# A change to a kernel

A Trainium2 kernel in Tile. Each change is traced through the code before it is run; then its result is given, and at the end why.

## The inputs

The reference program's inputs, by name, type and shape:

~~~text
x: float32 [1875, 256]
src: int32 [31875]
dst: int32 [31875]
edge_attr_32: float32 [31875, 32]
edge_type_8: int32 [31875]
edge_weight: float32 [31875]
L0_gnn_W1: float32 [4, 256, 256]
L0_gnn_b1: float32 [4, 256]
L0_gnn_W2: float32 [4, 256, 256]
L0_gnn_b2: float32 [4, 256]
L0_gnn_eW: float32 [4, 32, 256]
L0_gnn_eb: float32 [4, 256]
L0_gnn_eps: float32 [4]
L0_gnn_gamma: float32 [4, 256]
L0_gnn_beta: float32 [4, 256]
L0_ffn_attention_mask: float32 [8, 1, 1, 256]
L0_ffn_wr: float32 [256, 1]
L0_ffn_br: float32 [1]
L0_ffn_w1: float32 [256, 1024]
L0_ffn_b1: float32 [1024]
L0_ffn_w2: float32 [1024, 256]
L0_ffn_b2: float32 [256]
L1_gnn_W: float32 [8, 256, 256]
L1_gnn_attn_src: float32 [8, 32]
L1_gnn_attn_dst: float32 [8, 32]
L1_ffn_gate_w: float32 [256, 8]
L1_ffn_gate_b: float32 [8]
L1_ffn_w1: float32 [8, 256, 1024]
L1_ffn_b1: float32 [8, 1024]
L1_ffn_w2: float32 [8, 1024, 256]
L1_ffn_b2: float32 [8, 256]
L2_gnn_W1: float32 [256, 256]
L2_gnn_b1: float32 [256]
L2_gnn_W2: float32 [256, 256]
L2_gnn_b2: float32 [256]
L2_ffn_Wr: float32 [256, 8]
L2_ffn_br: float32 [8]
L2_ffn_ln_g: float32 [8, 256]
L2_ffn_ln_b: float32 [8, 256]
L2_ffn_W1: float32 [8, 256, 1024]
L2_ffn_b1: float32 [8, 1024]
L2_ffn_W2: float32 [8, 1024, 256]
L2_ffn_b2: float32 [8, 256]
L3_gnn_W: float32 [256, 256]
L3_gnn_b: float32 [256]
L3_ffn_gate_w: float32 [256, 16]
L3_ffn_gate_b: float32 [16]
L3_ffn_w1: float32 [16, 256, 512]
L3_ffn_b1: float32 [16, 512]
L3_ffn_w2: float32 [16, 512, 256]
L3_ffn_b2: float32 [16, 256]
L3_ffn_gamma: float32 [256]
L3_ffn_beta: float32 [256]
~~~

## The kernel

This version passes the check below. Parts that the changes do not touch are left out, as marked.

~~~python
from contextlib import ExitStack
import numpy as np
import concourse.bass as bass
import concourse.tile as tile
from concourse import mybir
from concourse._compat import with_exitstack
F32 = mybir.dt.float32
I32 = mybir.dt.int32
BF16 = mybir.dt.bfloat16
AF = mybir.ActivationFunctionType
ALU = mybir.AluOpType
AX = mybir.AxisListType
PSUM = bass.MemoryType.PSUM
DRAM = bass.MemoryType.DRAM
P = 128
N = 1875
NT = 15
NP = NT * P
E = 31875
ET = 250
EP = ET * P
D = 256
KD = D // P
ED = 32
# ... lines 25 to 28 left out
CW = CH * P
EG = 10
R, H, HD = 8, 8, 32
CAP = 293
LN_EPS = 1e-5
BIG = 1e30
FMAX = 3.4028234663852886e38
WT = 18
WLAST = 12
WIN = [WT] * (NT - 1) + [WLAST]
WCOL = sum(WIN)
WG = 7
GN = 16
GT = 3
NG = NP // GN
GP = P // GN
GCOL = NG * GT
SL = 256
# ... lines 47 to 50 left out
    return bass.AP(tensor=ap.tensor, offset=ap.offset, ap=[[0, P], [1, n]])
def by_tile(ap):
    return ap.rearrange("(t p) d -> p t d", p=P)
class Net:
    def __init__(self, ctx, tc, a, out):
        self.tc, self.nc, self.a, self.out = tc, tc.nc, a, out
        self.const = ctx.enter_context(tc.tile_pool(name="const", bufs=1))
        self.dram = ctx.enter_context(tc.tile_pool(name="dram", bufs=1, space=DRAM))
        self.groups = []
        self.constants()
    def constants(self):
# ... lines 62 to 71 left out
        nc.gpsimd.iota(jp, pattern=[[1, P]], base=0, channel_multiplier=-1,
                       allow_small_or_imprecise_dtypes=True)
        self.ident = const.tile([P, P], F32, name="ident")
        nc.vector.tensor_scalar(self.ident, jp, 0.0, None, op0=ALU.is_equal)
        self.before = const.tile([P, P], F32, name="before")
        nc.vector.tensor_scalar(self.before, jp, 0.0, None, op0=ALU.is_lt)
# ... lines 78 to 87 left out
        nc.gpsimd.iota(self.pcol, pattern=[[0, 1]], base=0, channel_multiplier=1,
                       allow_small_or_imprecise_dtypes=True)
        self.rank = const.tile([P, 16], F32, name="rank")
        nc.gpsimd.iota(self.rank, pattern=[[1, 16]], base=-100, channel_multiplier=0,
                       allow_small_or_imprecise_dtypes=True)
        self.steps = const.tile([P, 64], F32, name="steps")
        nc.gpsimd.iota(self.steps, pattern=[[1, 64]], base=0, channel_multiplier=0,
                       allow_small_or_imprecise_dtypes=True)
        self.token = const.tile([P, NT], F32, name="token")
        nc.gpsimd.iota(self.token, pattern=[[P, NT]], base=0, channel_multiplier=1,
                       allow_small_or_imprecise_dtypes=True)
# ... lines 99 to 111 left out
        self.deg = const.tile([P, NT], F32, name="deg")
    def plan(self):
# ... lines 114 to 117 left out
        with tc.tile_pool(name="pl", bufs=1) as sb, tc.tile_pool(
            name="plp", bufs=2, space=PSUM
        ) as ps:
# ... lines 121 to 126 left out
            rows = sb.tile([half, 2, 5, P], F32, name="rows")
# ... lines 128 to 156 left out
            st = sb.tile([1, NT + 3], F32, name="st")
            nc.vector.tensor_copy(st, tot[0:1, :])
            n = sb.tile([1, NT], F32, name="n")
            nc.vector.tensor_tensor(n[:, 0:NT - 1], st[:, 1:NT], st[:, 0:NT - 1], ALU.subtract)
            nc.vector.tensor_scalar(n[:, NT - 1:NT], st[:, NT - 1:NT], -1.0,
                                    float(E + P * (WT - WLAST)), op0=ALU.mult, op1=ALU.add)
            most = sb.tile([1, 5], F32, name="most")
            nc.vector.tensor_reduce(most[:, 0:1], n, AX.X, ALU.max)
            nc.vector.tensor_scalar(most[:, 0:1], most[:, 0:1], float(P * WT), None, op0=ALU.is_le)
            nc.vector.tensor_scalar(most[:, 1:4], st[:, NT:NT + 3], 0.5, None, op0=ALU.is_lt)
# ... lines 167 to 169 left out
            nc.vector.tensor_scalar(self.starts[:, 0:NT - 1], st[:, 0:NT - 1], float(EP - P * WT),
                                    None, op0=ALU.min)
            nc.vector.tensor_scalar(self.starts[:, NT - 1:NT], st[:, NT - 1:NT],
                                    float(EP - P * WLAST), None, op0=ALU.min)
    def windows(self):
        nc, tc, a = self.nc, self.tc, self.a
        one = self.wpool
        i32 = {n: one.tile([P, WCOL], I32, name=f"w_{n}") for n in ("src", "tsrc")}
        self.wsrc, self.wtsrc = i32["src"], i32["tsrc"]
        self.wdst = one.tile([P, WCOL], F32, name="w_dst")
        self.wtype = one.tile([P, WCOL], F32, name="w_type")
        self.wwt = one.tile([P, WCOL], F32, name="w_wt")
        self.wfirst = one.tile([P, WCOL], F32, name="w_first")
        self.wlast = one.tile([P, WCOL], F32, name="w_last")
        self.iota = one.tile([P, P], F32, name="iota")
        nc.gpsimd.iota(self.iota, pattern=[[1, P]], base=0, channel_multiplier=0,
                       allow_small_or_imprecise_dtypes=True)
        with tc.tile_pool(name="wn", bufs=1) as sb, tc.tile_pool(
            name="wnp", bufs=3, space=PSUM
        ) as ps:
            first = sb.tile([P, NT, WT], F32, name="firstnode")
            nc.gpsimd.iota(first, pattern=[[P, NT], [0, WT]], base=0, channel_multiplier=0,
                           allow_small_or_imprecise_dtypes=True)
            first = first.rearrange("p t j -> p (t j)")
            groups = [list(range(g, min(g + WG, NT))) for g in range(0, NT, WG)]
            starts = []
            for t in range(NT):
                starts.append(nc.values_load(
                    self.starts[0:1, t:t + 1], engines=[mybir.EngineType.SP], min_val=0,
                    max_val=EP - P * WIN[t],
                    skip_runtime_bounds_check_because="counts of edges, held to the range"))
            for ts in groups:
                n = sum(WIN[t] for t in ts)
                c0 = ts[0] * WT
                w = sb.tile([n, 7, P], F32, name=f"rows{ts[0]}")
                for t in ts:
                    r = (t - ts[0]) * WT
                    nc.sync.dma_start(
                        w[r:r + WIN[t], 0:5, :],
                        self.lin[:, bass.ds(starts[t], P * WIN[t])].rearrange(
# ... lines 210 to 215 left out
                cs = slice(c0, c0 + n)
                for i, out in enumerate((self.wsrc, self.wtsrc, self.wdst, self.wtype, self.wwt,
                                         self.wfirst, self.wlast)):
                    pt = ps.tile([P, n], F32, name="wcol")
                    nc.tensor.transpose(pt, w[:, i, :], self.ident[:n, :n])
                    if i == 2:
                        nc.vector.tensor_tensor(out[:, cs], pt, first[:, cs], ALU.subtract)
# ... lines 223 to 226 left out
    def group_rows(self, one, sb, ps):
        nc = self.nc
        self.grow = one.tile([P, GCOL], F32, name="g_row")
        self.gcol = one.tile([P, GCOL], F32, name="g_col")
        self.gwt = one.tile([P, GCOL], F32, name="g_wt")
        less = sb.tile([P, NT, GP], F32, name="g_less")
        for j in range(GP):
            lt = sb.tile([P, WCOL], F32, name="g_lt", bufs=2)
            nc.vector.tensor_scalar(lt, self.wdst, float(j * GN), None, op0=ALU.is_lt)
            n = (NT - 1) * WT
            nc.vector.tensor_reduce(less[:, :NT - 1, j:j + 1],
                                    lt[:, :n].rearrange("p (t j) -> p t j", j=WT), AX.X, ALU.add)
            nc.vector.tensor_reduce(less[:, NT - 1, j:j + 1], lt[:, n:], AX.X, ALU.add)
        pc = ps.tile([P, 2, GN * NT], F32, name="padj").rearrange("p i n -> p (i n)")[:, :NG]
        nc.tensor.matmul(pc, self.ones, less.rearrange("p t g -> p (t g)"), start=True, stop=True)
        at = sb.tile([1, NT, GP], F32, name="g_at")
        nc.vector.tensor_copy(at, self.starts[0:1, 0:NT, None].to_broadcast([1, NT, GP]))
        nc.vector.tensor_tensor(at, at, pc[0:1, :].rearrange("p (t g) -> p t g", g=GP), ALU.add)
        start = one.tile([1, NG], I32, name="g_start")
        nc.vector.tensor_scalar(start, at.rearrange("p t g -> p (t g)"), float(EP - GT * P), None,
                                op0=ALU.min)
        self.grows = []
        step = NG // 3
        n = step * GT
        for q in range(3):
            w = one.tile([n, 3, P], F32, name=f"g_rows{q}")
            for g in range(step):
                v = nc.values_load(start[0:1, q * step + g:q * step + g + 1],
                                   engines=[mybir.EngineType.SP], min_val=0, max_val=EP - GT * P,
                                   skip_runtime_bounds_check_because="counts of edges, held to the range")
                self.later(nc.sync.dma_start(
                    w[g * GT:(g + 1) * GT, :, :],
                    self.lin[0:5:2, bass.ds(v, GT * P)].rearrange("i (u p) -> u i p", p=P)))
            self.grows.append(w)
    def group_columns(self, q, sb, ps):
        nc = self.nc
        n = NG // 3 * GT
        w = self.grows[q]
        first = sb.tile([P, NG // 3, GT], F32, name="g_first")
        self.later(nc.gpsimd.iota(first, pattern=[[GN, NG // 3], [0, GT]], base=q * GN * (NG // 3),
                                  channel_multiplier=0, allow_small_or_imprecise_dtypes=True))
        cs = slice(q * n, (q + 1) * n)
        src = sb.tile([P, n], I32, name="g_src")
        high = sb.tile([P, n], I32, name="g_high")
        highf = sb.tile([P, n], F32, name="g_highf")
        for i in range(3):
            pt = ps.tile([P, 2, GN * NT], F32, name="padj").rearrange("p i n -> p (i n)")[:, :n]
            nc.tensor.transpose(pt, w[:, i, :], self.ident[:n, :n])
            if i == 0:
                nc.vector.tensor_copy(src, pt)
                nc.vector.tensor_scalar(high, src, P.bit_length() - 1, None,
                                        op0=ALU.logical_shift_right)
                nc.vector.tensor_copy(highf, high)
                nc.vector.scalar_tensor_tensor(self.grow[:, cs], highf, -float(P), pt,
                                               op0=ALU.mult, op1=ALU.add)
            elif i == 1:
                nc.vector.tensor_tensor(self.gcol[:, cs], pt, first.rearrange("p g u -> p (g u)"),
                                        ALU.subtract)
                nc.vector.scalar_tensor_tensor(self.gcol[:, cs], self.gcol[:, cs], float(NT),
# ... lines 286 to 312 stand in the diff
        for t in range(NT):
            v = self.a["edge_attr_32"][:, bass.ds(starts[t], P * WIN[t])].rearrange(
                "d (j p) -> d j p", p=P)
            for i in range(4):
                k = -(-(WIN[t] - i) // 4)
                nc.sync.dma_start(self.attr[i * ED:(i + 1) * ED, t, 0:k, :], v[:, i:WIN[t]:4, :])
    def fast(self):
        with self.tc.tile_pool(name="win", bufs=1) as self.wpool:
            self.fast_layer0_gnn()
            self.layer0_ffn()
            self.fast_layer1_gnn()
            self.layer1_ffn()
            self.degrees()
            self.fast_layer2_gnn()
            self.layer2_ffn()
            self.fast_layer3_gnn()
            self.layer3_ffn()
        self.store()
    def slow(self):
        self.first_edges()
        self.prepare_experts()
        self.layer0_gnn()
        self.layer0_ffn()
        self.layer1_gnn()
        self.layer1_ffn()
        self.layer2_gnn()
        self.layer2_ffn()
# ... lines 340 to 346 left out
    def member(self, out, c, weighted=False):
        nc = self.nc
        if weighted:
            nc.vector.tensor_scalar(out, self.iota, self.wdst[:, c:c + 1], self.wwt[:, c:c + 1],
                                    op0=ALU.is_equal, op1=ALU.mult)
        else:
            nc.vector.tensor_scalar(out, self.iota, self.wdst[:, c:c + 1], None, op0=ALU.is_equal)
    def norm_rows(self, out, x, sb):
        nc = self.nc
        st = sb.tile([P, 6], F32, name="n_st")
        mv = sb.tile([P, 2], F32, name="n_mv")
        nc.vector.bn_stats(st, x)
        nc.vector.bn_aggr(mv, st)
        ve = sb.tile([P, 1], F32, name="n_ve")
        nc.vector.tensor_scalar(ve, mv[:, 1:2], LN_EPS, None, op0=ALU.add)
        rs = sb.tile([P, 1], F32, name="n_rs")
        self.rsqrt(rs, ve, sb)
        nc.vector.tensor_scalar(out, x, mv[:, 0:1], rs, op0=ALU.subtract, op1=ALU.mult)
    def turned(self, out, x, ps, tag="mm"):
        nc = self.nc
        t = ps.tile([P, KD, P], F32, name=tag)
        for c in range(KD):
            nc.tensor.transpose(t[:, c, :], x[:, c * P:(c + 1) * P], self.ident)
        nc.scalar.copy(out, t)
    def fast_layer0_gnn(self):
        nc, tc, a = self.nc, self.tc, self.a
        with ExitStack() as ctx:
            one = ctx.enter_context(tc.tile_pool(name="q1", bufs=1))
            wp = ctx.enter_context(tc.tile_pool(name="qw", bufs=2))
            y = one.tile([P, NT, D], F32, name="y")
            self.adj = self.dram.tile([NT, P, NT, P], F32, name="adj")
            self.wide = one.tile([P, GN * NT], F32, name="wide")
            nc.gpsimd.iota(self.wide, pattern=[[1, GN * NT]], base=0, channel_multiplier=0,
                           allow_small_or_imprecise_dtypes=True)
            h = one.tile([P, NT, D], F32, name="hres")
            tables = [self.dram.tile([NP, D], F32, name=f"qt{l}") for l in range(4)]
            ebs = []
            for l in range(4):
                ebs.append(self.vector_row(one, a["L0_gnn_eb"][l], f"eb{l}"))
            with tc.tile_pool(name="qn", bufs=1) as sb:
                self.layernorm(y, self.x, sb)
                t0 = sb.tile([P, NT, D], F32, name="tab0")
                nc.vector.tensor_tensor(t0, y, ebs[0][:, None, :].to_broadcast([P, NT, D]),
                                        ALU.add)
                nc.sync.dma_start(by_tile(tables[0]), t0)
            starts = self.windows()
            w = self.gine_weights(0, wp)
# ... lines 394 to 401 stand in the diff
                "mm": ctx.enter_context(tc.tile_pool(name="qx", bufs=1, space=PSUM)),
                "ad": ctx.enter_context(tc.tile_pool(name="qd", bufs=1, space=PSUM)),
                "st": ctx.enter_context(tc.tile_pool(name="qt", bufs=1)),
# ... lines 405 to 418 stand in the diff
        w = {
            "w1": self.weight(wp, a["L0_gnn_W1"][l], "w1"),
            "w2": self.weight(wp, a["L0_gnn_W2"][l], "w2"),
            "b1": self.vector_col(wp, a["L0_gnn_b1"][l], D, "b1"),
            "b2": self.vector_row(wp, a["L0_gnn_b2"][l], "b2"),
            "eps": self.vector_row(wp, a["L0_gnn_eps"][l:l + 1], "eps", 1),
            "gam": self.vector_row(wp, a["L0_gnn_gamma"][nxt], "gam"),
            "bet": self.vector_row(wp, a["L0_gnn_beta"][nxt], "bet"),
        }
        nc.vector.tensor_scalar(w["eps"], w["eps"], 1.0, None, op0=ALU.add)
        ew = wp.tile([P, D], F32, name="ew")
        for i in range(4):
# ... lines 431 to 515 stand in the diff
        width = D + H
        table = self.dram.tile([R * NP, width], F32, name="rq_h")
        with ExitStack() as ctx:
            keep = ctx.enter_context(tc.tile_pool(name="rq0", bufs=1))
            adst = keep.tile([P, NT, R, H], F32, name="adst")
            with ExitStack() as c2:
                one = c2.enter_context(tc.tile_pool(name="rq1", bufs=1))
                sb = c2.enter_context(tc.tile_pool(name="rq2", bufs=2))
                ps = c2.enter_context(tc.tile_pool(name="rqp", bufs=2, space=PSUM))
                att = one.tile([P, KD, 2 * H], F32, name="att")
                nc.vector.memset(att, 0.0)
                for i, n in enumerate(("L1_gnn_attn_src", "L1_gnn_attn_dst")):
                    for h in range(H):
                        q = (h % 4) * HD
                        nc.sync.dma_start(att[q:q + HD, h // 4, i * H + h:i * H + h + 1],
                                          a[n][h:h + 1, :].rearrange("o d -> d o"))
                xl = one.tile([P, NT, D], F32, name="xl")
                self.layernorm(xl, self.x, one)
                xT = one.tile([P, KD, NP], F32, name="xT")
                self.transposed(xT, xl, ps)
                for r in range(R):
# ... lines 537 to 540 left out
                    for c in range(KD):
                        pa = ps.tile([P, 2 * H], F32, name="pa")
                        for kc in range(KD):
                            nc.tensor.matmul(pa, w[:, kc, c * P:(c + 1) * P], att[:, kc, :],
                                             start=kc == 0, stop=kc == KD - 1)
                        nc.vector.tensor_copy(wx[:, c, D:], pa)
                    hr = sb.tile([P, NT, width], F32, name="hr")
                    for t in range(NT):
# ... lines 549 to 552 left out
                        nc.scalar.copy(hr[:, t, :], p[:, :width])
                        nc.vector.tensor_copy(adst[:, t, r, :], p[:, width:])
                    nc.sync.dma_start(by_tile(table[r * NP:(r + 1) * NP, :]), hr)
            with ExitStack() as c2:
                one = c2.enter_context(tc.tile_pool(name="rq3", bufs=1))
                hot = one.tile([P, WCOL, R], F32, name="typehot")
                nc.vector.tensor_tensor(
                    hot, self.iota[:, None, :R].to_broadcast([P, WCOL, R]),
                    self.wtype[:, :, None].to_broadcast([P, WCOL, R]), ALU.is_equal)
# ... lines 562 to 567 left out
                pools = {
                    "g": c2.enter_context(tc.tile_pool(name="rqg", bufs=4)),
                    "k": c2.enter_context(tc.tile_pool(name="rqk", bufs=3)),
                    "s": c2.enter_context(tc.tile_pool(name="rqs", bufs=2)),
                    "o": c2.enter_context(tc.tile_pool(name="rqo", bufs=1)),
                    "b": c2.enter_context(tc.tile_pool(name="rqb", bufs=2)),
                    "pt": c2.enter_context(tc.tile_pool(name="rqt", bufs=2, space=PSUM)),
                    "pz": c2.enter_context(tc.tile_pool(name="rqz", bufs=2, space=PSUM)),
                    "pm": c2.enter_context(tc.tile_pool(name="rqm", bufs=1, space=PSUM)),
                    "pa": c2.enter_context(tc.tile_pool(name="rqa", bufs=2, space=PSUM)),
                }
                stage = {}
                for t in range(NT + 2):
# ... lines 581 to 584 left out
                    if 0 <= t - 2 < NT:
                        self.attention_sums(stage.pop(t - 2), pools)
                    if 0 <= t - 1 < NT:
                        self.attention_weights(stage[t - 1], pools)
    def in_three(self, out, x, rest):
        nc = self.nc
        nc.scalar.copy(out[0], x)
        nc.vector.tensor_tensor(rest[0], x, out[0], ALU.subtract)
        nc.scalar.copy(out[1], rest[0])
        nc.vector.tensor_tensor(rest[1], rest[0], out[1], ALU.subtract)
        nc.scalar.copy(out[2], rest[1])
    def attention_edges(self, t, table, ad3, hot, pools):
        nc = self.nc
        n = WIN[t]
        c0 = t * WT
        sb = pools["b"]
        g = pools["g"].tile([P, n, D + H], F32, name="g")
        for j in range(n):
            self.gather(g[:, j, :], table, self.wtsrc[:, c0 + j:c0 + j + 1])
        s16 = pools["k"].tile([P, n, P], BF16, name="s16")
        nc.vector.tensor_tensor(s16, self.iota[:, None, :].to_broadcast([P, n, P]),
                                self.wdst[:, c0:c0 + n, None].to_broadcast([P, n, P]), ALU.is_equal)
        row = pools["o"].tile([P, n * P], F32, name="dstrow")
        nc.sync.dma_start(row, self.lin[2:3, bass.ds(self.wstarts[t], n * P)].to_broadcast([P, n * P]))
        sT = pools["s"].tile([P, n, P], BF16, name="sT")
        nc.vector.tensor_scalar(sT.rearrange("p j e -> p (j e)"), row, self.token[:, t:t + 1], None,
                                op0=ALU.is_equal)
        z = pools["o"].tile([P, n, R * H], F32, name="z")
        for j0 in range(0, n, 8):
            k = min(8, n - j0)
            pz = pools["pz"].tile([P, k, R * H], F32, name="pz")
            for j in range(k):
                for i in range(3):
                    nc.tensor.matmul(pz[:, j, :], sT[:, j0 + j, :], ad3[:, i, t, :], start=i == 0,
                                     stop=i == 2)
            nc.vector.tensor_tensor(
                z[:, j0:j0 + k, :].rearrange("p j (r h) -> p (j r) h", h=H),
                pz.rearrange("p j (r h) -> p (j r) h", h=H),
                hot[:, c0 + j0:c0 + j0 + k, :].rearrange("p j r -> p (j r)")[:, :, None]
                .to_broadcast([P, k * R, H]), ALU.mult)
# ... lines 625 to 627 left out
        for j0 in range(0, n, 16):
# ... lines 629 to 631 left out
            nc.scalar.copy(fb, self.wfirst[:, c0 + j0:c0 + j0 + k, None].to_broadcast([P, k, H]))
            pt = pools["pt"].tile([P, P], F32, name="pt")
            nc.tensor.transpose(pt[:q], fb.rearrange("p j h -> p (j h)"), self.ident)
# ... lines 635 to 643 left out
        sb, ps = pools["b"], pools["pt"]
# ... lines 645 to 669 left out
        sb = pools["b"]
# ... lines 671 to 697 left out
    def attention_sums(self, a, pools):
# ... lines 699 to 701 left out
        sb = pools["b"]
        acc = pools["pa"].tile([P, D + H], F32, name="acc")
# ... lines 704 to 713 left out
    def adjacency_tiles(self, pool):
        out = []
        for t in range(NT):
            at = pool.tile([P, NT, P], F32, name=f"adj{t}")
# ... lines 718 to 722 left out
    def fast_gcn(self, pre, x, adj, wb, done):
        nc, tc = self.nc, self.tc
        with ExitStack() as ctx:
# ... lines 726 to 738 left out
            for t in range(NT):
                acc = ps.tile([P, D], F32, name="acc")
# ... lines 741 to 749 left out
    def fast_layer2_gnn(self):
        nc, tc, a = self.nc, self.tc, self.a
        with tc.tile_pool(name="q2a", bufs=1) as ap, tc.tile_pool(name="q2", bufs=1) as one:
            ws = [self.gcn_weights(one, i, a[f"L2_gnn_W{i}"], a[f"L2_gnn_b{i}"]) for i in (1, 2)]
            adj = self.adjacency_tiles(ap)
# ... lines 755 to 771 left out
    def fast_layer3_gnn(self):
        nc, tc, a = self.nc, self.tc, self.a
        with tc.tile_pool(name="q3a", bufs=1) as ap, tc.tile_pool(name="q3", bufs=1) as one:
            ws = self.gcn_weights(one, 3, a["L3_gnn_W"], a["L3_gnn_b"])
            adj = self.adjacency_tiles(ap)
# ... lines 777 to 785 left out
    def first_edges(self):
        nc = self.nc
        self.put = self.const.tile([P, ET], I32, name="put")
        with self.tc.tile_pool(name="fe", bufs=3) as sb, self.tc.tile_pool(
            name="fep", bufs=3, space=PSUM
        ) as ps, self.tc.tile_pool(name="fe1", bufs=1) as one:
# ... lines 792 to 798 left out
            later = one.tile([P, ET], F32, name="later")
# ... lines 800 to 810 left out
    def gather(self, out, table, at):
        self.nc.gpsimd.indirect_dma_start(
            out=out, out_offset=None, in_=table,
            in_offset=bass.IndirectOffsetOnAxis(ap=at, axis=0))
# ... lines 815 to 837 left out
    def tables(self, name, width):
# ... lines 839 to 845 left out
    def rsqrt(self, out, v, sb):
        nc = self.nc
        shape = list(v.shape)
        sd = sb.tile(shape, F32, name="rs_sd")
        nc.scalar.activation(sd, v, AF.Sqrt)
        r = sb.tile(shape, F32, name="rs_r")
        nc.vector.reciprocal(r, sd)
        q = sb.tile(shape, F32, name="rs_q")
        nc.vector.tensor_tensor(q, r, r, ALU.mult)
        nc.vector.tensor_tensor(q, q, v, ALU.mult)
        nc.vector.tensor_scalar(q, q, -0.5, 1.5, op0=ALU.mult, op1=ALU.add)
        nc.vector.tensor_tensor(out, r, q, ALU.mult)
    def layernorm(self, out, x, sb):
        nc = self.nc
        st = sb.tile([P, NT, 6], F32, name="ln_st")
        mv = sb.tile([P, NT, 2], F32, name="ln_mv")
# ... lines 862 to 864 left out
        ve = sb.tile([P, NT], F32, name="ln_ve")
        nc.vector.tensor_scalar(ve, mv[:, :, 1], LN_EPS, None, op0=ALU.add)
        rs = sb.tile([P, NT], F32, name="ln_rs")
# ... lines 868 to 875 left out
    def transposed(self, out, x, ps, rows=NP):
# ... lines 877 to 889 left out
    def vector_row(self, sb, ap, name, n=D):
# ... lines 891 to 902 left out
    def added_up(self, out, tabs, sb, width, first=None):
# ... lines 904 to 911 left out
    def gine(self, l, y, out, skip):
        nc, tc, a = self.nc, self.tc, self.a
        width = D + 1 if l == 0 else D
# ... lines 915 to 917 left out
        with ExitStack() as ctx:
            one = ctx.enter_context(tc.tile_pool(name=f"gi{l}", bufs=1))
            ea = ctx.enter_context(tc.tile_pool(name=f"gea{l}", bufs=2))
# ... lines 921 to 923 left out
            ew = one.tile([ED + 1, D], F32, name="ew")
            nc.sync.dma_start(ew[0:ED, :], a["L0_gnn_eW"][l])
            nc.sync.dma_start(ew[ED:ED + 1, :], a["L0_gnn_eb"][l:l + 1, :])
            for k in range(ET):
                if k % EG == 0:
                    at = ea.tile([ED + 1, EG * P], F32, name="at")
# ... lines 930 to 942 left out
        with ExitStack() as ctx:
# ... lines 944 to 946 left out
            w1 = self.weight(one, a["L0_gnn_W1"][l], "w1")
            w2 = self.weight(one, a["L0_gnn_W2"][l], "w2")
            b1 = self.vector_col(one, a["L0_gnn_b1"][l], D, "b1")
            b2 = self.vector_row(one, a["L0_gnn_b2"][l], "b2")
            eps = self.vector_row(one, a["L0_gnn_eps"][l:l + 1], "eps", 1)
# ... lines 952 to 960 left out
            uT = one.tile([P, KD, NP], F32, name="uT")
            for c in range(NCH):
                for m in range(KD):
                    p1 = ps.tile([P, CW], F32, name="p1")
# ... lines 965 to 968 left out
                    nc.scalar.activation(uT[:, m, c * CW:(c + 1) * CW], p1, AF.Relu,
                                         bias=b1[:, m:m + 1])
            for t in range(NT):
                p2 = ps.tile([P, D], F32, name="p2")
# ... lines 973 to 979 left out
    def spread(self, k, m, width, tabs, sb, ps, weighted=False):
        nc = self.nc
        t = self.dst_row(k, ps)
        s = sb.tile([P, P], F32, name="same")
        col = self.dstf[:, k:k + 1]
# ... lines 985 to 988 left out
        po = ps.tile([P, width], F32, name="sums")
# ... lines 990 to 995 left out
        with tc.tile_pool(name="l0", bufs=1) as one:
# ... lines 997 to 1013 left out
    def ffn_block(self, pools, xT, w1, w2, b1, fc, act, chunk, done):
        nc = self.nc
        sb, ps, po = pools
        cols = slice(chunk * CW, (chunk + 1) * CW)
        hT = sb.tile([P, fc, CW], F32, name="hidT")
        for m in range(fc):
            p1 = ps.tile([P, CW], F32, name="hid")
# ... lines 1021 to 1024 left out
        for i in range(CH):
            p2 = po.tile([P, D], F32, name="out")
# ... lines 1027 to 1050 left out
    def first_max(self, hot, top, v, sb):
# ... lines 1052 to 1058 left out
        at = sb.tile([P, NT], F32, name="fm_at")
# ... lines 1060 to 1083 left out
    def layer0_ffn(self):
        nc, tc, a = self.nc, self.tc, self.a
        keep = N // 2 - 1
        with ExitStack() as ctx:
# ... lines 1088 to 1091 left out
            w1 = self.weight(one, a["L0_ffn_w1"], "w1")
            w2 = self.weight(one, a["L0_ffn_w2"], "w2")
            b1 = self.vector_col(one, a["L0_ffn_b1"], 4 * D, "b1")
            b2 = self.vector_row(one, a["L0_ffn_b2"], "b2")
            br = self.vector_row(one, a["L0_ffn_br"], "br", 1)
            wr = self.weight(one, a["L0_ffn_wr"], "wr")
            hid = ctx.enter_context(tc.tile_pool(name="f0h", bufs=2))
            with tc.tile_pool(name="f0a", bufs=1) as sb, tc.tile_pool(
                name="f0p", bufs=2, space=PSUM
            ) as ps:
# ... lines 1102 to 1105 left out
                row = sb.tile([P, NP], F32, name="row")
# ... lines 1107 to 1117 left out
                at = sb.tile([P, N], F32, name="at")
# ... lines 1119 to 1139 left out
            def done(t, p):
# ... lines 1141 to 1147 left out
    def layer1_ffn(self):
# ... lines 1149 to 1153 left out
        with ExitStack() as ctx:
            one = ctx.enter_context(tc.tile_pool(name="f1", bufs=1))
            gate = one.tile([P, NT], F32, name="gate")
            slot = one.tile([P, NT], I32, name="slot")
# ... lines 1158 to 1271 left out
        self.later(nc.gpsimd.iota(own, pattern=[[P, n], [0, 2]], base=2 * NP, channel_multiplier=1,
                                  allow_small_or_imprecise_dtypes=True))
        nc.vector.memset(own[:, :, 0:1], 0.0)
        slots = self.dram.tile([n * P + 2 * P, D + 2], F32, name=f"{name}_slots")
        to = by_tile(slots[0:n * P, :])
# ... lines 1277 to 1294 left out
        tiles = most_tiles(en)
        shape = [P, NT, en]
        both = sb.tile(shape, F32, name="both")
# ... lines 1298 to 1302 left out
        total = ps.tile(shape, F32, name="total")
# ... lines 1304 to 1331 left out
        at = sb.tile(shape, F32, name="at")
# ... lines 1333 to 1359 left out
    def few_experts(self, pre, act, en, f, expert, filled, slots, outs, small, acc, w1n, w2n,
# ... lines 1361 to 1365 left out
        with ExitStack() as ctx:
# ... lines 1367 to 1370 left out
            po = ctx.enter_context(tc.tile_pool(name=f"{pre}r", bufs=3, space=PSUM))
# ... lines 1372 to 1377 left out
                w1 = wp.tile([P, KD, f], F32, name="w1")
# ... lines 1379 to 1382 left out
                w2 = wp.tile([P, fc, D], F32, name="w2")
# ... lines 1384 to 1417 left out
                    s = sb.tile([P, 2, D], F32, name="sum", bufs=6)
# ... lines 1419 to 1424 left out
        b2 = sb.tile([en, D], F32, name="b2")
# ... lines 1426 to 1434 left out
    def prepare_experts(self):
        self.room1 = self.slot_rows1()
        with self.tc.tile_pool(name="pe", bufs=1) as sb:
            self.room2 = self.slot_rows("f2", R, sb)
            self.room3 = self.slot_rows("f3", 16, sb)
            self.small2 = self.small_columns("f2", R, [("L2_ffn_b1", 4 * D), ("L2_ffn_ln_g", D),
                                                       ("L2_ffn_ln_b", D)], sb)
            self.small3 = self.small_columns("f3", 16, [("L3_ffn_b1", 2 * D)], sb)
# ... lines 1443 to 1446 left out
            rows = one.tile([P, NT, 2, D + 2], F32, name="rows")
# ... lines 1448 to 1483 left out
            rows = one.tile([P, NT, 2, D + 2], F32, name="rows")
# ... lines 1485 to 1521 left out
        width = D + H
        ha = self.dram.tile([R * NP, D], F32, name="rg_h")
        at = self.dram.tile([R * NP, 2 * H], F32, name="rg_a")
        am = self.dram.tile([NP, H], F32, name="rg_m")
        maxs = self.tables("rg_mx", H)
        sums = self.tables("rg_s", width)
# ... lines 1528 to 1547 left out
                    pa = ps.tile([P, 2 * H], F32, name="pa")
# ... lines 1549 to 1621 left out
        row = ps.tile([P, H, P], F32, name="srow")
# ... lines 1623 to 1636 left out
        with self.tc.tile_pool(name="dg", bufs=1) as sb:
# ... lines 1638 to 1682 left out
        with tc.tile_pool(name="g2", bufs=1) as one:
# ... lines 1684 to 1694 left out
        with tc.tile_pool(name="g3", bufs=1) as one:
# ... lines 1696 to 1715 left out
    def edges(v):
        v = np.asarray(v)
        return np.ascontiguousarray(v.reshape(ET, P).T)
    a = {k: np.ascontiguousarray(v) for k, v in inputs.items()}
    a.pop("L0_ffn_attention_mask")
    more = EP - E
# ... lines 1722 to 1744 left out
~~~

## The check

Each version is built for the chip and then run in the instruction-level simulator with its race detector on. The run must end, and the outputs must be finite and agree with the reference within bounds. A version can fail by a data race, a semaphore race, a deadlock, NaN or inf, wrong values, a read of memory that it has not written, or a refusal by the build. The simulator fills memory that was never written with NaN and refuses most reads of bytes that still belong to an earlier tile. Tile gives a tile its slot at its first write; tiles of one tag take their slots in the order in which the code first writes them, while other ready work may be reordered; a deadlock over slots is found when the kernel is built.

## Change 1, to the kernel above

~~~diff
--- before.py
+++ after.py
@@ -286,27 +286,33 @@
                                                highf, op0=ALU.mult, op1=ALU.add)
             else:
                 nc.vector.tensor_copy(self.gwt[:, cs], pt)
-    def adjacency(self, pair, pools):
-        nc = self.nc
-        t, q = divmod(2 * pair, GP)
-        if q == 0:
-            self.adj_stage = pools["st"].tile([P, NT, P], F32, name="adj")
-        pa = pools["ad"].tile([P, 2, GN * NT], F32, name="padj")
-        for i in range(2):
-            for u in range(GT):
-                c = (2 * pair + i) * GT + u
-                row = pools["r"].tile([P, P], F32, name="row")
-                nc.vector.tensor_scalar(row, self.iota, self.grow[:, c:c + 1], None,
-                                        op0=ALU.is_equal)
-                col = pools["c"].tile([P, GN * NT], F32, name="col")
-                nc.vector.tensor_scalar(col, self.wide, self.gcol[:, c:c + 1], self.gwt[:, c:c + 1],
-                                        op0=ALU.is_equal, op1=ALU.mult)
-                nc.tensor.matmul(pa[:, i, :], row, col, start=u == 0, stop=u == GT - 1)
-        nc.scalar.copy(
-            self.adj_stage[:, :, q * GN:(q + 2) * GN].rearrange("p a (i n) -> p i n a", i=2),
-            pa.rearrange("p i (n a) -> p i n a", a=NT))
-        if q == GP - 2:
-            nc.sync.dma_start(self.adj[t], self.adj_stage)
+    def adjacency(self, pools):
+        nc, pin = self.nc, self.later
+        for pair in range(NG // 2):
+            t, q = divmod(2 * pair, GP)
+            if q == 0:
+                self.adj_stage = pools["st"].tile([P, NT, P], F32, name="adj")
+            pa = pools["ad"].tile([P, 2, GN * NT], F32, name="padj")
+            for i in range(2):
+                for u in range(GT):
+                    c = (2 * pair + i) * GT + u
+                    row = pools["r"].tile([P, P], F32, name="row")
+                    pin(nc.vector.tensor_scalar(row, self.iota, self.grow[:, c:c + 1], None,
+                                                op0=ALU.is_equal))
+                    col = pools["c"].tile([P, GN * NT], F32, name="col")
+                    pin(nc.vector.tensor_scalar(col, self.wide, self.gcol[:, c:c + 1],
+                                                self.gwt[:, c:c + 1], op0=ALU.is_equal,
+                                                op1=ALU.mult))
+                    yield "rows"
+                    pin(nc.tensor.matmul(pa[:, i, :], row, col, start=u == 0, stop=u == GT - 1))
+                    if u < GT - 1 or i == 0:
+                        yield "sum"
+            pin(nc.scalar.copy(
+                self.adj_stage[:, :, q * GN:(q + 2) * GN].rearrange("p a (i n) -> p i n a", i=2),
+                pa.rearrange("p i (n a) -> p i n a", a=NT)))
+            if q == GP - 2:
+                nc.sync.dma_start(self.adj[t], self.adj_stage)
+            yield "pair"
     def window_attrs(self, one, starts):
         nc = self.nc
         self.attr = one.tile([P, NT, -(-WT // 4), P], F32, name="w_attr")
@@ -394,8 +400,8 @@
             pools = {
                 "g": ctx.enter_context(tc.tile_pool(name="qg", bufs=10)),
                 "m": ctx.enter_context(tc.tile_pool(name="qm", bufs=4)),
-                "s": ctx.enter_context(tc.tile_pool(name="qs", bufs=18)),
-                "r": ctx.enter_context(tc.tile_pool(name="qr", bufs=6)),
+                "s": ctx.enter_context(tc.tile_pool(name="qs", bufs=6)),
+                "r": ctx.enter_context(tc.tile_pool(name="qr", bufs=4)),
                 "e": ctx.enter_context(tc.tile_pool(name="qe", bufs=2)),
                 "pe": ctx.enter_context(tc.tile_pool(name="qp", bufs=1, space=PSUM)),
                 "pa": ctx.enter_context(tc.tile_pool(name="qa", bufs=2, space=PSUM)),
@@ -405,14 +411,10 @@
                 "c": ctx.enter_context(tc.tile_pool(name="qc", bufs=4)),
             }
             self.window_attrs(one, starts)
-            self.pairs = 0
             with tc.tile_pool(name="gc", bufs=1) as sb:
                 self.group_rows(one, sb, pools["ad"])
             pools["gc"] = ctx.enter_context(tc.tile_pool(name="gk", bufs=1))
-            for l in range(4):
-                self.fast_gine(l, y, h, tables, ebs, w, pools)
-                if l < 3:
-                    w = self.gine_weights(l + 1, wp)
+            self.fast_gine(y, h, tables, ebs, w, wp, pools)
     def gine_weights(self, l, wp):
         nc, a = self.nc, self.a
         nxt = (l + 1) % 4
@@ -431,85 +433,158 @@
             nc.sync.dma_start(ew[i * ED:(i + 1) * ED, :], a["L0_gnn_eW"][l])
         w["ew"] = ew
         return w
-    def fast_gine(self, l, y, h, tables, ebs, w, pools):
-        nc = self.nc
-        width = D + 1 if l == 0 else D
-        ew = w["ew"]
-        for t in range(NT):
-            if l == 1 and t == 3:
-                self.prepare_experts()
+    def fast_gine(self, y, h, tables, ebs, w, wp, pools):
+        nc, pin = self.nc, self.later
+        AHEAD, GATHERS = 4, 8
+        items = []
+        for l in range(4):
+            for t in range(NT):
+                for u in range(0, WIN[t], 8):
+                    n = min(8, WIN[t] - u)
+                    if n == 8:
+                        js = [(u + i, u + i + 4) for i in range(4)]
+                    else:
+                        js = [(u + i, u + i + 1) for i in range(0, n, 2)]
+                    items += [(l, t, j) for j in js]
+        total = len(items)
+        ws = {0: w}
+        gs, pes, ms, ss, accs = {}, {}, {}, {}, {}
+        def gather(q):
+            l, t, js = items[q]
+            gs[q] = pools["g"].tile([P, 2, D], F32, name="g")
+            for v, j in enumerate(js):
+                self.gather(gs[q][:, v, :], tables[l], self.wsrc[:, t * WT + j:t * WT + j + 1])
+        def edges(q):
+            l, t, js = items[q]
+            pes[q] = pools["pe"].tile([P, 2, D], F32, name=f"pe{q % 4}")
+            for v, j in enumerate(js):
+                i = j % 4
+                pin(nc.tensor.matmul(pes[q][:, v, :], self.attr[i * ED:(i + 1) * ED, t, j // 4, :],
+                                     ws[l]["ew"][i * ED:(i + 1) * ED, :], start=True, stop=True))
+        def members(q):
+            l, t, js = items[q]
+            c, step = t * WT + js[0], js[1] - js[0]
+            ss[q] = pools["s"].tile([P, 2, P], F32, name="s")
+            pin(nc.vector.tensor_tensor(
+                ss[q], self.iota[:, None, :].to_broadcast([P, 2, P]),
+                self.wdst[:, c:c + step + 1:step, None].to_broadcast([P, 2, P]), ALU.is_equal))
+        def messages(q):
+            l, t, js = items[q]
+            g = gs.pop(q)
+            m = pools["m"].tile([P, 2, D + 1 if l == 0 else D], F32, name="m")
+            pin(nc.vector.tensor_tensor(g, g, pes.pop(q), ALU.add))
+            pin(nc.scalar.activation(m[:, :, :D], g, AF.Relu))
+            if l == 0:
+                c, step = t * WT + js[0], js[1] - js[0]
+                pin(nc.scalar.copy(m[:, :, D:], self.wwt[:, c:c + step + 1:step, None]))
+            ms[q] = m
+        def sums(q):
+            l, t, js = items[q]
+            if js[0] == 0:
+                accs[t] = pools["pa"].tile([P, D + 1 if l == 0 else D], F32, name="acc")
+            m, s = ms.pop(q), ss.pop(q)
+            last = q + 1 == total or items[q + 1][1] != t
+            for v in range(2):
+                pin(nc.tensor.matmul(accs[t], s[:, v, :], m[:, v, :], start=js[v] == 0,
+                                     stop=last and v == 1))
+            return last
+        adj = self.adjacency(pools)
+        state = {"g": 0, "units": 0, "at": "pair"}
+        def advance():
+            state["at"] = next(adj, None)
+            state["units"] += 1
+        def gathers(to, layer):
+            while state["g"] < min(to, total) and items[state["g"]][0] <= layer:
+                gather(state["g"])
+                state["g"] += 1
+        gathers(GATHERS, 0)
+        for q in range(AHEAD):
+            edges(q)
+        members(0)
+        messages(0)
+        node = None
+        for q, (l, t, js) in enumerate(items):
             slot = l * NT + t
-            if slot in (5, 10, 15):
-                self.group_columns(slot // 5 - 1, pools["gc"], pools["ad"])
-            while self.pairs * (4 * NT - 9) < (slot - 8) * (NG // 2):
-                self.adjacency(self.pairs, pools)
-                self.pairs += 1
-            acc = pools["pa"].tile([P, width], F32, name="acc")
-            done = 0
-            for u in range(0, WIN[t], 8):
-                tiles = list(range(u, min(u + 8, WIN[t])))
-                pes, gs = {}, {}
-                for j in tiles:
-                    i, v = j % 4, (j - u) // 4
-                    if v == 0:
-                        gs[i] = pools["g"].tile([P, 2, D], F32, name="g")
-                        pes[i] = pools["pe"].tile([P, 2, D], F32, name=f"pe{i}")
-                    self.gather(gs[i][:, v, :], tables[l], self.wsrc[:, t * WT + j:t * WT + j + 1])
-                    nc.tensor.matmul(pes[i][:, v, :], self.attr[i * ED:(i + 1) * ED, t, j // 4, :],
-                                     ew[i * ED:(i + 1) * ED, :], start=True, stop=True)
-                for i in sorted(gs):
-                    js = [j for j in tiles if j % 4 == i]
-                    k = len(js)
-                    m = pools["m"].tile([P, 2, width], F32, name="m")
-                    nc.vector.tensor_tensor(gs[i][:, :k, :], gs[i][:, :k, :], pes[i][:, :k, :],
-                                            ALU.add)
-                    nc.scalar.activation(m[:, :k, :D], gs[i][:, :k, :], AF.Relu)
-                    if l == 0:
-                        c = t * WT + js[0]
-                        nc.vector.tensor_copy(m[:, :k, D:], self.wwt[:, c:c + 4 * k - 3:4, None])
-                    for v, j in enumerate(js):
-                        c = t * WT + j
-                        s = pools["s"].tile([P, P], F32, name="s")
-                        self.member(s, c)
-                        nc.tensor.matmul(acc, s, m[:, v, :], start=done == 0,
-                                         stop=done == WIN[t] - 1)
-                        done += 1
-            self.fast_gine_node(l, t, acc, y, h, tables, ebs, w, pools)
+            if js[0] == 0:
+                if t == 2 and l < 3:
+                    ws[l + 1] = self.gine_weights(l + 1, wp)
+                if slot == NT + 3:
+                    self.prepare_experts()
+                if slot in (5, 10, 15):
+                    while state["at"] != "pair":
+                        advance()
+                    self.group_columns(slot // 5 - 1, pools["gc"], pools["ad"])
+            if q + AHEAD < total:
+                edges(q + AHEAD)
+            end = sums(q)
+            if end and t == NT - 1:
+                for _ in self.fast_gine_node(l, t, accs.pop(t), y, h, tables, ebs, ws[l], pools):
+                    pass
+            elif node is not None:
+                node = next(node, None) and node
+            if end and t < NT - 1:
+                node = self.fast_gine_node(l, t, accs.pop(t), y, h, tables, ebs, ws[l], pools)
+                next(node)
+            gathers(q + 1 + GATHERS, l if not (end and t == NT - 1) else l + 1)
+            while state["units"] * (total - 110) < (q - 90) * 2 * NG * GT and state["at"]:
+                advance()
+            if q + 1 < total:
+                members(q + 1)
+                messages(q + 1)
+        while state["at"]:
+            advance()
     def fast_gine_node(self, l, t, acc, y, h, tables, ebs, w, pools):
-        nc = self.nc
+        nc, pin = self.nc, self.later
         sb, ps = pools["e"], pools["mm"]
+        yield True
         if l == 0:
-            nc.vector.tensor_scalar(self.deg[:, t:t + 1], acc[:, D:D + 1], 1.0, None, op0=ALU.add)
+            pin(nc.vector.tensor_scalar(self.deg[:, t:t + 1], acc[:, D:D + 1], 1.0, None,
+                                        op0=ALU.add))
         z = sb.tile([P, D], F32, name="z")
-        nc.vector.scalar_tensor_tensor(z, y[:, t, :], w["eps"], acc[:, :D], op0=ALU.mult,
-                                       op1=ALU.add)
+        pin(nc.vector.scalar_tensor_tensor(z, y[:, t, :], w["eps"], acc[:, :D], op0=ALU.mult,
+                                           op1=ALU.add))
         zT = sb.tile([P, KD, P], F32, name="zT")
-        self.turned(zT, z, ps)
+        pz = ps.tile([P, KD, P], F32, name="mm")
+        for c in range(KD):
+            pin(nc.tensor.transpose(pz[:, c, :], z[:, c * P:(c + 1) * P], self.ident))
+        pin(nc.scalar.copy(zT, pz))
+        if l:
+            skip = sb.tile([P, D], F32, name="skip")
+            pin(nc.vector.tensor_tensor(skip, h[:, t, :], w["b2"], ALU.add))
+        yield True
         p1 = ps.tile([P, KD, P], F32, name="mm")
         uT = sb.tile([P, KD, P], F32, name="uT")
         for m in range(KD):
             for kc in range(KD):
-                nc.tensor.matmul(p1[:, m, :], w["w1"][:, kc, m * P:(m + 1) * P], zT[:, kc, :],
-                                 start=kc == 0, stop=kc == KD - 1)
-            nc.scalar.activation(uT[:, m, :], p1[:, m, :], AF.Relu, bias=w["b1"][:, m:m + 1])
+                pin(nc.tensor.matmul(p1[:, m, :], w["w1"][:, kc, m * P:(m + 1) * P], zT[:, kc, :],
+                                     start=kc == 0, stop=kc == KD - 1))
+            pin(nc.scalar.activation(uT[:, m, :], p1[:, m, :], AF.Relu, bias=w["b1"][:, m:m + 1]))
+        yield True
         p2 = ps.tile([P, KD, P], F32, name="mm")
         p2 = p2.rearrange("p c n -> p (c n)")
         for kc in range(KD):
-            nc.tensor.matmul(p2, uT[:, kc, :], w["w2"][:, kc, :], start=kc == 0, stop=kc == KD - 1)
-        if l:
-            skip = sb.tile([P, D], F32, name="skip")
-            nc.vector.tensor_tensor(skip, h[:, t, :], w["b2"], ALU.add)
-        nc.vector.tensor_tensor(h[:, t, :], skip if l else w["b2"], p2, ALU.add)
+            pin(nc.tensor.matmul(p2, uT[:, kc, :], w["w2"][:, kc, :], start=kc == 0,
+                                 stop=kc == KD - 1))
+        x = h[:, t, :]
+        pin(nc.vector.tensor_tensor(x, skip if l else w["b2"], p2, ALU.add))
+        st = sb.tile([P, 6], F32, name="n_st")
+        mv = sb.tile([P, 2], F32, name="n_mv")
+        pin(nc.vector.bn_stats(st, x))
+        pin(nc.vector.bn_aggr(mv, st))
+        ve = sb.tile([P, 1], F32, name="n_ve")
+        pin(nc.vector.tensor_scalar(ve, mv[:, 1:2], LN_EPS, None, op0=ALU.add))
+        rs = sb.tile([P, 1], F32, name="n_rs")
+        self.rsqrt(rs, ve, sb)
         o = y[:, t, :]
-        self.norm_rows(o, h[:, t, :], sb)
-        nc.vector.tensor_tensor(o, o, w["gam"], ALU.mult)
-        nc.vector.tensor_tensor(o, o, w["bet"], ALU.add)
-        nc.scalar.activation(o, o, AF.Relu)
+        pin(nc.vector.scalar_tensor_tensor(o, x, mv[:, 0:1], w["gam"], op0=ALU.subtract,
+                                           op1=ALU.mult))
+        pin(nc.vector.scalar_tensor_tensor(o, o, rs, w["bet"], op0=ALU.mult, op1=ALU.add))
+        pin(nc.scalar.activation(o, o, AF.Relu))
         if l == 3:
-            nc.vector.tensor_tensor(self.x[:, t, :], self.x[:, t, :], o, ALU.add)
+            pin(nc.vector.tensor_tensor(self.x[:, t, :], self.x[:, t, :], o, ALU.add))
         else:
             row = sb.tile([P, D], F32, name="row")
-            nc.vector.tensor_tensor(row, o, ebs[l + 1], ALU.add)
+            pin(nc.vector.tensor_tensor(row, o, ebs[l + 1], ALU.add))
             nc.sync.dma_start(tables[l + 1][t * P:(t + 1) * P, :], row)
     def fast_layer1_gnn(self):
         nc, tc, a = self.nc, self.tc, self.a
~~~

### Trace

1. The hunks in order.
- Hunk 1: `adjacency` becomes a generator over 60 pairs, yielding "rows", "sum", "pair"; tags `row` (pool "r"), `col`, `padj`, `adj`.
- Hunk 2: pool "s" 18 to 6 slots, pool "r" 6 to 4.
- Hunk 3: `self.pairs` and the layer loop go; one call to `fast_gine`.
- Hunk 4a: `fast_gine` becomes a pipeline over `items`; tags `g`, `pe0`..`pe3`, `s` (now `[P, 2, P]`), `m`, `acc`; the `wwt` copy moves to ScalarE.
- Hunk 4b: `fast_gine_node` becomes a generator; `turned` and `norm_rows` are inlined; `skip` moves earlier.

2. Items. For `WIN[t] = 18`: u = 0 and u = 8 give four pairs each, (0,4)..(3,7) and (8,12)..(11,15). u = 16 has n = 2 and gives (16,17). That is 9 items. For `WLAST = 12`: u = 0 gives four pairs; u = 8 has n = 4 and gives (8,9) and (10,11), 6 items. A layer has 14·9 + 6 = 132 items and `total` = 528. Every column appears once.

3. The `pe` tile in the short blocks. `edges(q)` allocates `pools["pe"].tile([P, 2, D], F32, name=f"pe{q % 4}")`. That is 2·256·4 = 2048 bytes per partition, exactly one bank. Both matmuls of an item write it, at `pes[q][:, v, :]`, with operands `self.attr[i * ED:(i + 1) * ED, ...]` and `ew[i * ED:(i + 1) * ED, :]`, where `i = j % 4`. The Trainium skill, page "TensorE: Matmul & The Clock Gate", states that the row tile follows the start partition of the SBUF operands. So i picks the row tile: 0, 32, 64 or 96.

4. Do the two matmuls of an item share a row tile? For (u+i, u+i+4) the two values of `j % 4` agree: item 0 has j = 0 and 4, both at partition 0. Item 8 is (16,17): j = 16 gives i = 0, j = 17 gives i = 1. Two K = 32 matmuls from rows 0–31 and rows 32–63 write columns 0–255 and 256–511 of the one bank of `pe0`, on all 128 partitions. In tile 14, (8,9) pairs rows 0 and 32, and (10,11) pairs rows 64 and 96. The old code keyed the tile by row tile, `name=f"pe{i}"` with `pes[i]`, so columns 16 and 17 went to `pe0` and `pe1`, separate banks. The new key `q % 4` drops that separation.

5. Is anything between the two writes? They are consecutive calls in `for v, j in enumerate(js)`. Their outputs are disjoint halves, so no data dependency joins them, and both are on TensorE, where Tile gives queue order only. The Trainium skill, page "PSUM — Partial Sum Buffer", states that different row tiles may not access one bank at the same time, that software must synchronise them, and that two such writes of one tiling mode into one bank and quadrant raise the collision error at 4 or more fp32 columns per matmul. Program-order start does not keep them apart, since matmuls of different row tiles overlap in the array. The body of `self.later` is left out; no printed line places a semaphore wait between the two. Item 8 is issued at q = 4 by `edges(q + AHEAD)`, in layer 0, tile 0. This is a PSUM bank conflict, repeated 16 times per layer.

6. Slots of `pe`. The prologue writes `pe0`..`pe3` for items 0..3, and `messages(0)` reads `pe0`. At q = 0, `edges(4)` takes `pe0` after that read. At trip q, `edges(q + 4)` follows `messages(q)` from the end of trip q − 1. At q = 523, `edges(527)` is the last. One slot per tag suffices.

7. Other slot counts. `gathers(q + 1 + GATHERS, ...)` runs before `messages(q + 1)`, so items q+1..q+8 hold 8 `g` tiles of 10 slots. `s` and `m` are written at the end of trip q and read by `sums(q + 1)` next, well inside 6 and 4 slots. `row` and `col` are consumed one unit after they are written.

8. Node stages against `acc` (2 slots). Tile 0 ends at q = 8, where the generator stops at its first `yield True`. At q = 9, `sums` opens `accs[1]` in the second slot, then stage 1 reads `acc` of tile 0. Stages 2 and 3 run at q = 10 and 11; the exhausted generator returns None, so `node` clears. Tile 14 has 6 items, so tile 13's node finishes on its third, before the last-tile branch. The `mm` tiles `pz`, `p1`, `p2` are each read within their own stage.

9. Tables across layers. At the end of tile 14 the node is drained by the `for _ in` loop, which issues the last `dma_start(tables[l + 1]...)`. Only then does `gathers(..., l + 1)` admit the next layer. For q = 131, `edges(132..135)` came earlier and need only `ws[1]["ew"]`, loaded at `t == 2`. With `wp` at 2 slots, `ws[2]` at layer 1, tile 2 reuses the slot of `ws[0]`, last read at q = 131.

10. Adjacency pacing. A pair yields 6 "rows", 5 "sum" and 1 "pair", 12 units; 60 pairs give 720 = 2·120·3. Units start at q = 91, after `group_columns(0)` at slot 5 (q = 45) and `group_columns(1)` at slot 10 (q = 90). At slot 15 (q = 132) about 71 units have run, near pair 5; the last third starts at pair 40. The `while state["at"] != "pair"` loop closes the open `padj` before `group_columns` takes the single slot. In `pa`, group i = 0 stops before i = 1 starts, so the cleared bits lose nothing.

11. Accumulation and new operands. `start=js[v] == 0` holds only for item (0,4), v = 0; `stop` falls on the tile's last item. `acc` is at most 257·4 = 1028 bytes. The slice `c:c + step + 1:step` gives two columns; for tile 14, (10,11), it ends at 264 = `WCOL`. The ScalarE copy of `wwt` is SBUF to SBUF in fp32. Normalisation becomes (x − mean)·gam·rs + bet, the same product in another order. `skip` reads `h[:, t, :]` before stage 3 overwrites it. Pool "s" shrinks from 18·512 to 6·1024 bytes.

12. Weighing. Slots, ordering and arithmetic close on printed lines. The open fault is step 5: two row tiles writing the one bank of `pe0` at item 8, early in layer 0 and on every schedule. The forecast is a failure as a PSUM bank conflict, a data race; a refusal of the same pair at build time is the lesser possibility.

Verdict before the run: it fails with a data race (chance of passing: 17 in 100).

### Result

The version failed with a data race.

~~~text
PsumBankConflict: PSUM bank conflict (core 0): PE WRITE(pe0_1241) and the earlier PE WRITE(pe0_1241) both use PSUM bank 0, partitions 0-31, and nothing orders them: the earlier instruction is PE instruction #58 and engine PE is only synchronized with PE instructions through #43. PSUM collision: two Tensor Engine matmuls from different row tiles (stationary operands at SBUF partitions 0 and 32, tiling mode 32x128) write the same PSUM bank quadrant (partitions 0-127 and 0-127) without ordering. The PE array runs different row tiles of one tiling mode concurrently; on trn2 this is NRT error 1004 (PSUM_COLLISION) at 4 or more fp32 columns per matmul and silently wrong sums at 1-2 columns.
Prior Instruction I-1242 :  PE Matmult wait:S[DVE_49]>=2645 out=[dt.float32@pe0_1241_set:[[512, 128], [1, 256]]] in=[dt.float32@ew_462_set:[[256, 32], [1, 256]], dt.float32@w_attr_500_set+512:[[9600, 32], [1, 128]]] start_tensor_calc=True stop_tensor_calc=True tile_size=(32, 128) tile_position=(0, 0)  update:S[PE_49]++1
Current Instruction I-1243 :  PE Matmult out=[dt.float32@pe0_1241_set+256:[[512, 128], [1, 256]]] in=[dt.float32@ew_462_set+8192:[[256, 32], [1, 256]], dt.float32@w_attr_500_set+307712:[[9600, 32], [1, 128]]] start_tensor_calc=True stop_tensor_calc=True tile_size=(32, 128) tile_position=(32, 0)  update:S[PE_49]++1
~~~

## Trying a fix

Step 5 found it: I-1242 and I-1243 are columns 16 and 17, attr offsets 512 and 32·9600+512, row tiles 0 and 32, both writing `pe0_1241` in bank 0. The current write is I-1243; the earlier is PE #58, known only through #43. Short blocks need one column per item.

~~~diff
--- before.py
+++ after.py
@@ -445,5 +445,5 @@
                         js = [(u + i, u + i + 4) for i in range(4)]
                     else:
-                        js = [(u + i, u + i + 1) for i in range(0, n, 2)]
+                        js = [(u + i,) for i in range(n)]
                     items += [(l, t, j) for j in js]
         total = len(items)
@@ -464,18 +464,22 @@
         def members(q):
             l, t, js = items[q]
-            c, step = t * WT + js[0], js[1] - js[0]
+            k = len(js)
+            c, step = t * WT + js[0], js[-1] - js[0] or 1
             ss[q] = pools["s"].tile([P, 2, P], F32, name="s")
             pin(nc.vector.tensor_tensor(
-                ss[q], self.iota[:, None, :].to_broadcast([P, 2, P]),
-                self.wdst[:, c:c + step + 1:step, None].to_broadcast([P, 2, P]), ALU.is_equal))
+                ss[q][:, :k, :], self.iota[:, None, :].to_broadcast([P, k, P]),
+                self.wdst[:, c:c + (k - 1) * step + 1:step, None].to_broadcast([P, k, P]),
+                ALU.is_equal))
         def messages(q):
             l, t, js = items[q]
-            g = gs.pop(q)
+            k = len(js)
+            g = gs.pop(q)[:, :k, :]
             m = pools["m"].tile([P, 2, D + 1 if l == 0 else D], F32, name="m")
-            pin(nc.vector.tensor_tensor(g, g, pes.pop(q), ALU.add))
-            pin(nc.scalar.activation(m[:, :, :D], g, AF.Relu))
+            pin(nc.vector.tensor_tensor(g, g, pes.pop(q)[:, :k, :], ALU.add))
+            pin(nc.scalar.activation(m[:, :k, :D], g, AF.Relu))
             if l == 0:
-                c, step = t * WT + js[0], js[1] - js[0]
-                pin(nc.scalar.copy(m[:, :, D:], self.wwt[:, c:c + step + 1:step, None]))
+                c, step = t * WT + js[0], js[-1] - js[0] or 1
+                pin(nc.scalar.copy(m[:, :k, D:],
+                                   self.wwt[:, c:c + (k - 1) * step + 1:step, None]))
             ms[q] = m
         def sums(q):
@@ -485,7 +489,7 @@
             m, s = ms.pop(q), ss.pop(q)
             last = q + 1 == total or items[q + 1][1] != t
-            for v in range(2):
+            for v in range(len(js)):
                 pin(nc.tensor.matmul(accs[t], s[:, v, :], m[:, v, :], start=js[v] == 0,
-                                     stop=last and v == 1))
+                                     stop=last and v == len(js) - 1))
             return last
         adj = self.adjacency(pools)
~~~

Each `pe` tile now has one row tile; reuse waits for the VectorE read. Unwritten halves of short items are never read. A layer has 14·10 + 8 = 148 items, `total` is 592. Slot counts in items hold; adjacency may start before `group_columns(1)` at q = 100, whose loop closes the open pair. No tile grows. The stop came early, so a later fault may have been hidden; passing is likelier. Chance of passing: 72 in 100.

The patched version passed the check.

The pass confirms the cure: each `pe` tile now takes its writes from one row tile. It was not run on a chip. Given up is the pairing in short blocks, so a layer has 148 items instead of 132. "Short blocks need one column per item" is too strong: separate banks or a wait would also do. The pacing constants 90 and 110 were left as they were.

## Why change 1 failed

The rule stands in the message and in the Trainium skill, page "PSUM — Partial Sum Buffer": different row tiles of one tiling mode run concurrently and may not write one bank and quadrant unordered. The original kernel was protected by `name=f"pe{i}"`, one tile per row tile. A chip would be harmed: at 256 columns both sources give error 1004 (not run).

The trace in hindsight. Steps 4 and 5 decided it, and they hold. Step 5 left open the left-out body of `self.later`; the message settles that doubt, since I-1243 shows no wait. The alternative in step 12, a refusal at build time, did not occur. The pairs (8,9) and (10,11) of tile 14 had the same form but were not reported, as the check stopped earlier. The patched version keeps the slot counts and node stages of steps 6 to 9, but not the item numbers of steps 2, 6 and 8 to 10: `group_columns(1)` now comes at q = 100, after units start at q = 91, and its loop closes the open pair first.

To carry over. When a change regroups row-tiled matmuls (K = 32 here) or renames the PSUM tag they write, list for every group, the short tail blocks included, the operand start partition of each matmul that shares a bank. Two different start partitions in one tiling mode may not write into one bank and quadrant unless a wait or an explicit drain stands between them; separate PSUM tiles in different banks, or operands at one start partition, also cure it.
